# A change to a kernel

A Trainium2 kernel in raw Bass. Each change is traced through the code before it is run; then its result is given, and at the end why.

## The inputs

From the reference program:

~~~python
kernel_name = 'mk_adaln_ffn_d1_seqx_r4_d3d012'
_drawn_inputs = setup_inputs
def setup_inputs(seed: int=0):
    np.random.seed(seed)
    _w = jnp.asarray
    def _rec_inputs():
        import jax
        import jax.numpy as jnp
        _rk = jax.random.key(seed)
        x = -1.394e-06 + 0.9999 * jax.random.normal(jax.random.fold_in(_rk, 1), (4, 512, 512), jnp.float32)
        _lenS = 512 - jax.random.randint(jax.random.fold_in(_rk, 7), (4,), 0, max(1, 512 // 4) + 1, jnp.int32)
        _lenS2 = 512 - jax.random.randint(jax.random.fold_in(_rk, 8), (4,), 0, max(1, 512 // 4) + 1, jnp.int32)
        cond_2048 = -0.00499425 + 1.0058 * jax.random.normal(jax.random.fold_in(_rk, 11), (4, 512), jnp.float32)
        return (x, cond_2048)
    x, cond_2048 = _rec_inputs()
    def _L0_cond_setup():
        import jax, jax.numpy as jnp
        import numpy as np
        B, T, D = (16, 128, 512)
        key = jax.random.key(seed)
        k0, k1, k2, k3 = jax.random.split(key, 4)
        scale = 1.0 / np.sqrt(D)
        return {'initial_state': jax.random.normal(k0, (B, D), jnp.float32), 'inputs': jax.random.normal(k1, (B, T, D), jnp.float32), 'W_ih': jax.random.normal(k2, (D, 3 * D), jnp.float32) * scale, 'W_hh': jax.random.normal(k3, (D, 3 * D), jnp.float32) * scale, 'b_ih': jnp.zeros((3 * D,), jnp.float32), 'b_hh': jnp.zeros((3 * D,), jnp.float32)}
    _L0_cond_all = _L0_cond_setup()
    _L0_cond_in = {k: v for k, v in _L0_cond_all.items() if k in ('W_ih', 'W_hh', 'b_ih', 'b_hh')}
    del _L0_cond_all
    def _L0_ffn_setup():
        import jax, jax.numpy as jnp
        import numpy as np
        B, T, D, E, H = (4, 512, 512, 4, 2048)
        TOPK = 2
        CAPACITY_FACTOR = 1
        key = jax.random.key(seed)
        k0, k1, k2, k3 = jax.random.split(key, 4)
        x = jax.random.normal(k0, (B, T, D), dtype=jnp.float32)
        Wg = jax.random.normal(k1, (D, E), dtype=jnp.float32) * 0.02
        bg = jnp.zeros((E,), dtype=jnp.float32)
        W1 = jax.random.normal(k2, (E, D, H), dtype=jnp.float32) * (1.0 / np.sqrt(D))
        W2 = jax.random.normal(k3, (E, H, D), dtype=jnp.float32) * (1.0 / np.sqrt(H))
        return {'x': x, 'Wg': Wg, 'bg': bg, 'W1': W1, 'W2': W2}
    _L0_ffn_all = _L0_ffn_setup()
    _L0_ffn_in = {k: v for k, v in _L0_ffn_all.items() if k in ('Wg', 'bg', 'W1', 'W2')}
    del _L0_ffn_all
    return {'x': x, 'cond_2048': cond_2048, 'L0_cond_W_ih': _L0_cond_in['W_ih'], 'L0_cond_W_hh': _L0_cond_in['W_hh'], 'L0_cond_b_ih': _L0_cond_in['b_ih'], 'L0_cond_b_hh': _L0_cond_in['b_hh'], 'L0_ffn_Wg': _L0_ffn_in['Wg'], 'L0_ffn_bg': _L0_ffn_in['bg'], 'L0_ffn_W1': _L0_ffn_in['W1'], 'L0_ffn_W2': _L0_ffn_in['W2']}
def setup_inputs(seed=0):
    import zlib
    import numpy as np
    out = dict(_drawn_inputs(seed))
    spreads = {'L0_cond_b_ih': (0.0, 0.1), 'L0_cond_b_hh': (0.0, 0.1), 'L0_ffn_bg': (0.0, 0.1)}
    factors = {'cond_2048': 3.948}
    for name, (base, spread) in spreads.items():
        noise = np.random.default_rng([zlib.crc32(name.encode()), seed]).standard_normal(out[name].shape)
        drawn = base * np.exp(spread * noise) if base else spread * noise
        out[name] = jnp.asarray(drawn.astype(out[name].dtype))
    for name, factor in factors.items():
        out[name] = (out[name] * factor).astype(out[name].dtype)
    return out
~~~

## The kernel

This version passes the check below. Parts that the changes do not touch are left out, as marked.

~~~python
from contextlib import ExitStack
import numpy as np
import concourse.bass as bass
from concourse import mybir
ALU = mybir.AluOpType
ACT = mybir.ActivationFunctionType
AX = mybir.AxisListType
RMAX = bass.bass_isa.ReduceOp.max
F32 = mybir.dt.float32
F16 = mybir.dt.float16
BF16 = mybir.dt.bfloat16
I32 = mybir.dt.int32
P = 128
SEG = 16
BURN = 8
ROUGH = 20
# ... lines 17 to 20 left out
WHH, STATE, W1, W2, WIH, XS, BIAS = range(7)
SEARCH_BITS = 3
SEARCH_PASSES = 10
def gru_moe(nc, x, x_t, cond_t, w_ih, w_hh, b_ih, b_hh, wg, bg, w1, w2, hs_rows, out):
    NB, T, D = x.shape
    N = NB * T
    E, _, H = w1.shape
    CAP = N // E
    L = T // SEG
    COLS = NB * SEG
    KD = D // P
    KH = H // P
    NT = N // P
    NG = CAP // P
    ROW = D + E
    GCOLS = 512
    NC_ = N // GCOLS
    STEPS_C = GCOLS // COLS
    NCAND = 2 ** SEARCH_BITS
    GI_RING = 3
    assert 2 * COLS == P and KD == 4 and NC_ == 4 and STEPS_C == BURN == 8 and NG == 4 and E == 4
    with ExitStack() as ctx:
        def sb(name, shape, dt=F32):
            return ctx.enter_context(nc.sbuf_tensor(name, shape, dt))
        def sem(name):
            return ctx.enter_context(nc.semaphore(name))
        ps = ctx.enter_context(nc.psum_tensor("ps", [P, 8, 512], F32))
        big = sb("big", [P, 3 * KD * N])
        wa = sb("wa", [P, KD * H])
        wb = sb("wb", [P, KD * 3 * D])
        hx = sb("hx", [P, (L + 1) * KD * COLS])
# ... lines 52 to 55 left out
        WM = KD * H
        w_parts = {W1: big[:, 0:WM].bitcast(F16).rearrange("p (i m) -> p i m", i=2),
                   W2: big[:, WM:2 * WM].bitcast(F16).rearrange("p (i m) -> p i m", i=2)}
# ... lines 59 to 69 stand in the diff
        wih_sb = big[:, 1 * CHUNK_GI:2 * CHUNK_GI].rearrange("p (k m) -> p k m", k=KD)
        whh_sb = big[:, 2 * CHUNK_GI:3 * CHUNK_GI].rearrange("p (k m) -> p k m", k=KD)
# ... lines 72 to 79 stand in the diff
        x_parts = hx[:, 0:KD * N].bitcast(F16).rearrange("p (n i k c) -> p n i k c", n=NC_, i=2, k=KD)
        hs = hx[:, :].rearrange("p (k l c) -> p k l c", l=L + 1, k=KD)
        hs_s = hx[:, :].rearrange("p (k l b s) -> p k l b s", k=KD, l=L + 1, s=SEG)
        HID_RING = 4
# ... lines 84 to 89 stand in the diff
            return wa[:, gone[0] - n:gone[0]]
        rz = gru_tmp(2 * KD * COLS).rearrange("p (j g c) -> p j g c", j=KD, g=2)
        rn = gru_tmp(KD * COLS).rearrange("p (j c) -> p j c", j=KD)
        cand_in = gru_tmp(KD * COLS).rearrange("p (j c) -> p j c", j=KD)
# ... lines 94 to 96 left out
        assert gone[0] <= KD * H
        ocand = sb("ocand", [P, KD, COLS])
        ocand_s = ocand[:, :, :].rearrange("p j (b s) -> p j b s", s=SEG)
        halves = sb("halves", [P, 2, KD, 2, COLS], F16)
# ... lines 101 to 108 stand in the diff
        onesb = sb("onesb", [P, P], BF16)
        before = sb("before", [P, P], BF16)
        same = sb("same", [P, P], BF16)
# ... lines 112 to 118 left out
        peak = sb("peak", [P, 8])
        peak_all = sb("peak_all", [P, 8])
        scale = sb("scale", [P, 8])
        unscale = sb("unscale", [P, 8])
        un_gi = sb("un_gi", [P, 1])
# ... lines 124 to 129 stand in the diff
        chunk_peak = sb("chunk_peak", [P, 4])
        x_peak = sb("x_peak", [P, 6])
# ... lines 132 to 138 left out
        worst = sb("worst", [P, 4])
        flag = sb("flag", [P, SEG + 1], I32)
        lg = sb("lg", [P, NT, E])
# ... lines 142 to 145 left out
        prob = sb("prob", [P, NT, E])
        score = sb("score", [P, E, NT])
        steps_i = sb("steps_i", [P, SEARCH_PASSES, NCAND], I32)
# ... lines 149 to 151 left out
        gt = sb("gt", [P, E, NT], BF16)
        eqp = sb("eqp", [P, E, 2 * NT], BF16)
# ... lines 154 to 160 stand in the diff
        p_out = sb("p_out", [P, NG])
        turn = sb("turn", [P, KD, P + E])
        turn_ps = ps[:, :, 0:2 * (P + E)].rearrange("p (n b) (k c) -> p n b k c", b=2, k=2)
        gate_ps = ps[:, 0:4, 0:3 * COLS].rearrange("p j (g c) -> p j g c", g=3)
# ... lines 165 to 177 stand in the diff
        block = ctx.enter_context(nc.Block())
        whh_src = w_hh.rearrange("(k p) m -> p k m", p=P)
        wih_src = w_ih.rearrange("(k p) m -> p k m", p=P)
# ... lines 181 to 187 stand in the diff
        INJECT = 2
        ORDER = ((INJECT, 0, 0), (INJECT, 1, 0), (HIGH, 1, 0), (INJECT, 2, 0), (HIGH, 0, 0), (HIGH, 2, 0),
                 (INJECT, 3, 0), (HIGH, 0, 1), (HIGH, 1, 1), (LOW, 1, 0), (HIGH, 2, 1), (LOW, 2, 0),
# ... lines 191 to 201 left out
        CHUNK_ORDER = (3, 0, 1, 2)
# ... lines 203 to 224 left out
        MADE_ROUND, STEPS_ROUND = KD * (L + 1), KD * L
        FIRST = BURN + L
        MADE_F, LOWS_F, STEPS_F = made(FIRST), lows(FIRST), KD * FIRST
        @block.sync
        def _(sp):
# ... lines 230 to 235 left out
            for n in range(1, NC_ - 1):
                sp.dma_start(xT[:, n, :, :], x_t[:, CHUNK_ORDER[n], :, :]).then_inc(S["x_loaded"][n - 1], 16)
            for k in range(2):
                sp.dma_start(xT[:, NC_ - 1, 2 * k:2 * k + 2, :], x_t[:, CHUNK_ORDER[NC_ - 1], 2 * k:2 * k + 2, :]
                             ).then_inc(S["x_loaded"][NC_ - 2 + k], 16)
            for k in range(KD):
                sp.dma_start(whh_sb[:, k, :], whh_src[:, k, :]).then_inc(S["whh_loaded"][k], 16)
# ... lines 243 to 252 stand in the diff
                    src = w_src[which][bass.ds(e, 1), :, c]
                    if which == W1:
                        src = src.rearrange("o p h -> (o p) h")
                    else:
# ... lines 257 to 275 stand in the diff
            def bank_free(t):
                if t >= 8:
                    pe.wait_ge(S["gi_kept"], t - 7 if t < 16 else t - 3)
            for k in range(KD):
                if k % 2 == 0:
                    pe.wait_ge(S["first_loaded"][k // 2], 32)
                for m in range(4):
                    mm = pe.matmul(ps[:, gi_bank(m), :], wih_sb[:, k, m * P:(m + 1) * P], x_first[:, k, :],
# ... lines 284 to 369 left out
            def run(base, low_base, steps):
                for c in range(NC_):
                    with pe.Fori(0, STEPS_C // 2) as i:
                        for u in range(2):
                            done = KD * STEPS_C * c + 4 * u
                            gates(u, c, bass.ds(2 * COLS * i + u * COLS, COLS), base + 8 * i + done,
# ... lines 376 to 387 stand in the diff
                    go = pe.value_load(flag[0:1, bass.ds(r, 1)])
                    with pe.If(go > 0):
# ... lines 390 to 406 stand in the diff
                    mm = pe.matmul(ps[:, 6, 0:E * NCAND], onesb[:, :], above[:, n, :, :].rearrange("p e c -> p (e c)"),
                                   start=(n == 0), stop=(n == NT - 1))
                mm.then_inc(S["total_mm"], 1)
            def earlier_count(bank, maskp, more):
# ... lines 411 to 416 left out
                mm = pe.matmul(o, first_step[:, :], maskp[:, :, NT:2 * NT], start=False, stop=not more)
                if more:
                    for n in range(NT):
                        mm = pe.matmul(o, onesb[:, :], gt[:, :, n:n + 1].to_broadcast([P, E, NT]), start=False,
# ... lines 421 to 424 left out
            pe.wait_ge(S["sel_ready"], 1)
            earlier_count(7, selp, False).then_inc(S["pos_mm"], 1)
# ... lines 427 to 439 stand in the diff
                    mm.then_inc(S["tok_turned"], 1)
            def expert(e, last):
                pe.wait_ge(S["tokT_ready"], NG * e + NG)
                pe.wait_ge(S["w_low"], 4 * CHUNKS * e + 2 * CHUNKS)
                for m in range(KH):
                    if m >= 2:
                        pe.wait_ge(S["hid_made"], KH * e + m - 1)
                    for k in range(KD):
                        for n, (w, t) in enumerate(PRODUCTS):
                            mm = pe.matmul(ps[:, m % 2, :], w1p[:, w, k, m * P:(m + 1) * P], tokT[:, t, k, :],
# ... lines 450 to 454 left out
                for g in range(NG):
                    if g >= 2:
                        pe.wait_ge(S["y_ready"], NG * e + g - 1)
                    for k in range(KH):
                        if g == 0:
                            pe.wait_ge(S["hid_ready"], KH * e + k + 1)
                        for n, (w, h) in enumerate(PRODUCTS):
                            mm = pe.matmul(ps[:, 2 + g % 2, :], hid[:, h, k, g * P:(g + 1) * P], w2p[:, w, k, :],
                                           start=(k == 0 and n == 0), stop=(k == KH - 1 and n == 2))
# ... lines 464 to 469 stand in the diff
                expert(e, False)
            expert(E - 1, True)
        @block.scalar
        def _(act):
# ... lines 474 to 554 left out
                    x_high(i // STEPS_C + 1, i % STEPS_C)
            def run(steps, n):
# ... lines 557 to 562 stand in the diff
            with act.If(more > 0):
                with act.Fori(0, SEG - 1) as r:
                    act.wait_ge(S["flag_ready"], r + 1)
                    act.sem_inc(S["act_waited"], 1)
# ... lines 567 to 577 stand in the diff
                if c == 0:
                    act.wait_ge(S["w_scaled"], order + 1)
                act.activation(w_parts[which][:, HIGH, c * CHUNK:(c + 1) * CHUNK], stage[:, c * CHUNK:(c + 1) * CHUNK],
                               ACT.Copy, scale=scale[:, which:which + 1]).then_inc(S["w_high"], 1)
# ... lines 582 to 586 left out
            def hidden(e):
                for m in range(KH):
                    act.wait_ge(S["ffn1_mm"], KH * e + m + 1)
                    if m >= HID_RING:
                        act.wait_ge(S["hid_ready"], KH * e + m - HID_RING + 1)
                    act.activation(hid_full[:, m % HID_RING, :], ps[:, m % 2, :], ACT.Gelu,
                                   scale=un_hid_in[:, 0:1]).then_inc(S["hid_made"], 1)
                    act.wait_ge(S["hid_made"], KH * e + m + 1)
                    act.activation(hid[:, HIGH, m, :], hid_full[:, m % HID_RING, :], ACT.Copy,
# ... lines 596 to 603 stand in the diff
                for c in range(CHUNKS):
                    w_high(W1, c, 2 * e + 2)
# ... lines 606 to 608 left out
        def _(pool):
# ... lines 610 to 616 left out
            pool.affine_select(out=columns, in_=columns, compare_op=ALU.is_ge, fill=1.0, base=-COLS,
                               pattern=[[0, 2], [-1, COLS]], channel_multiplier=1).then_inc(S["pool_consts"], 1)
            pool.wait_ge(S["pool_consts"], 3)
            pool.memset(before[0:COLS, :], 0.0).then_inc(S["pool_consts"], 1)
            pool.wait_ge(S["pool_consts"], 4)
# ... lines 622 to 630 stand in the diff
            pool.iota(tok_id[0:COLS, :], [[2, NT]], base=0, channel_multiplier=L,
                      allow_small_or_imprecise_dtypes=True).then_inc(S["consts_pool"], 1)
            pool.wait_ge(S["consts_pool"], 4)
            pool.memset(earlier[:, :, :], 0.0).then_inc(S["pool_consts"], 1)
            pool.wait_ge(S["pool_consts"], 6)
# ... lines 636 to 644 left out
                pool.tensor_tensor(turn[:, k, 0:P], ident[:, :], ident[:, :], ALU.mult).then_inc(S["turn_ready"], 1)
# ... lines 646 to 649 left out
                        pool.sem_inc(S["pool_waited"], 1)
                    pool.tensor_tensor(zh[:, j, :], rz[:, j, 1, :], before(j), ALU.mult).then_inc(S["zh_done"], 1)
# ... lines 652 to 654 left out
                        pool.sem_inc(S["pool_waited"], 1)
# ... lines 656 to 670 left out
            for i in range(FIRST + L):
                step(held(i), held(i + 1), 1 - i % 2, KD * i, i >= ROUGH - 1)
            def run(steps):
# ... lines 674 to 679 stand in the diff
            with pool.If(more > 0):
                with pool.Fori(0, SEG - 1) as r:
                    pool.wait_ge(S["flag_ready"], r + 1)
                    pool.sem_inc(S["pool_waited"], 1)
# ... lines 684 to 686 left out
            def gather(e):
                pool.wait_ge(S["idx_ready"], e + 1)
                pool.sem_inc(S["pool_waited"], 1)
# ... lines 690 to 696 stand in the diff
                pool.indirect_dma_start(
                    out=out.rearrange("b t d -> (b t) d"),
                    out_offset=bass.IndirectOffsetOnAxis(ap=idx_out[:, g:g + 1], axis=0),
                    in_=y[:, g, :], in_offset=None, compute_op=ALU.add).then_inc(S["scattered"], 16)
            def peak_of(which, order):
                pool.wait_ge(S["w_peak"], order + 1)
                pool.sem_inc(S["pool_waited"], 1)
# ... lines 704 to 710 stand in the diff
            with pool.Fori(0, E - 1) as e:
                pool.wait_ge(S["latched"], e + 1)
                pool.sem_inc(S["pool_waited"], 1)
# ... lines 714 to 723 left out
        def _(dve):
# ... lines 725 to 730 left out
            dve.sem_inc(S["rn_done"], KD)
# ... lines 732 to 738 left out
            def link(ins):
                link_n[0] += 1
                ins.then_inc(S["chain"], 1)
                dve.wait_ge(S["chain"], link_n[0])
# ... lines 743 to 764 left out
            dve.tensor_copy(turn[:, :, P:P + E], wg_sb[:, :, :]).then_inc(S["turn_ready"], 1)
# ... lines 766 to 922 left out
                dve.sem_inc(S["low_ready"], KD)
# ... lines 924 to 960 left out
            def check(count):
                if POOL_LOWS:
# ... lines 963 to 985 stand in the diff
                    go = dve.value_load(flag[0:1, bass.ds(r, 1)])
# ... lines 987 to 993 stand in the diff
                for c in range(CHUNKS):
# ... lines 995 to 1005 stand in the diff
                dve.wait_ge(S["w_peak_all"], order + 1)
                dve.tensor_scalar(peak_all[:, col], peak_all[:, col], 1e-30, None, ALU.max).then_inc(S["prep"], 1)
                dve.wait_ge(S["prep"], PREPS * order + 1)
                dve.tensor_scalar(unscale[:, col].bitcast(I32), peak_all[:, col].bitcast(I32), 0x7F800000, None,
                                  ALU.bitwise_and).then_inc(S["prep"], 1)
                dve.wait_ge(S["prep"], PREPS * order + 2)
                dve.tensor_scalar(scale[:, col].bitcast(I32), unscale[:, col].bitcast(I32), -1.0,
                                  float((254 + SCALE_TO) << 23), ALU.mult, ALU.add)
                dve.tensor_scalar(unscale[:, col].bitcast(I32), unscale[:, col].bitcast(I32),
                                  -float(SCALE_TO << 23), None, ALU.add).then_inc(S["prep"], 1)
                dve.wait_ge(S["prep"], PREPS * order + 3)
            def w1_scales(order):
                dve.tensor_tensor(un_hid_in[:, :], unscale[:, W1:W1 + 1], unscale[:, STATE:STATE + 1], ALU.mult)
                dve.scalar_tensor_tensor(hid_scale[:, :], scale[:, W1:W1 + 1], HIDDEN_TO, scale[:, STATE:STATE + 1],
                                         ALU.mult, ALU.mult).then_inc(S["prep"], 1)
                dve.wait_ge(S["prep"], PREPS * order + 4)
                dve.sem_inc(S["w_scaled"], 1)
# ... lines 1023 to 1026 left out
                dve.sem_inc(S["w_scaled"], 1)
            def w_low(which, c, order):
                dve.wait_ge(S["w_high"], CHUNKS * order + c + 1)
                cols = slice(c * CHUNK, (c + 1) * CHUNK)
                dve.scalar_tensor_tensor(w_parts[which][:, LOW, cols], stage[:, cols], scale[:, which:which + 1],
                                         w_parts[which][:, HIGH, cols], ALU.mult, ALU.subtract).then_inc(S["w_low"], 2)
            dve.wait_ge(S["consts_pool"], 5)
            for v in range(2):
                dve.tensor_copy(same[v * COLS:(v + 1) * COLS, 0:COLS], ident[v * COLS:(v + 1) * COLS, v * COLS:(v + 1) * COLS])
                dve.tensor_copy(same[v * COLS:(v + 1) * COLS, COLS:P], ident[v * COLS:(v + 1) * COLS, v * COLS:(v + 1) * COLS])
            link(dve.memset(first_step[:, :], 0.0))
# ... lines 1038 to 1050 stand in the diff
            dve.tensor_tensor(cmp5[:, :, :, :], other, mine, ALU.is_equal)
            link(dve.tensor_reduce(lmax[:, :], lg[:, :, :], AX.X, ALU.max))
            link(dve.tensor_tensor(cmp5[:, :, :, :], cmp5[:, :, :, :],
                                   earlier[:, :, :].unsqueeze(1).to_broadcast([P, NT, E, E]), ALU.mult))
            dve.tensor_tensor(lg[:, :, :], lg[:, :, :], lmax[:, :].unsqueeze(2).to_broadcast([P, NT, E]),
# ... lines 1056 to 1088 stand in the diff
                                         ALU.mult).then_inc(S["chain"], 1)
# ... lines 1090 to 1117 stand in the diff
            def tokens_low(e):
                for g in range(NG):
                    dve.wait_ge(S["tok_high"], NG * e + g + 1)
# ... lines 1121 to 1136 left out
            def first_product(e, last):
                for m in range(KH):
                    hidden_low(e, m)
                    if m < 4 and not last:
                        one_hot(e + 1, range(4 * m, 4 * m + 4))
                    if m in W2_SPLIT_AT:
# ... lines 1143 to 1151 stand in the diff
            w2_scales(1)
            with dve.Fori(0, E - 1) as e:
# ... lines 1154 to 1201 left out
    shape = inputs['x'].shape
# ... lines 1203 to 1208 left out
~~~

## The check

Each version is built for the chip and then run in the instruction-level simulator with its race detector on. The run must end, and the outputs must be finite and agree with the reference within bounds. A version can fail by a data race, a semaphore race, a deadlock, NaN or inf, wrong values, a read of memory that it has not written, or a refusal by the build. The simulator fills memory that was never written with NaN and refuses most reads of bytes that still belong to an earlier tile.

## Change 1, to the kernel above

~~~diff
--- before.py
+++ after.py
@@ -59,11 +59,10 @@
         w1p = w_parts[W1].rearrange("p i (k h) -> p i k h", k=KD)
         w2p = w_parts[W2].rearrange("p i (k d) -> p i k d", k=KH)
         hid = big[:, 2 * WM:3 * WM].bitcast(F16).rearrange("p (i k c) -> p i k c", i=2, k=KH)
-        later = [WM]
+        later = [2 * WM]
         def take(n):
             later[0] += n
             return big[:, later[0] - n:later[0]]
-        rows = take(NT * ROW).rearrange("p (n d) -> p n d", n=NT)
         cmp4 = take(NT * E * E).rearrange("p (n e f) -> p n e f", n=NT, e=E)
         cmp5 = take(NT * E * E).rearrange("p (n e f) -> p n e f", n=NT, e=E)
         above = take(E * NCAND * NT // 2).bitcast(BF16).rearrange("p (n e c) -> p n e c", e=E, c=NCAND)
@@ -72,8 +71,6 @@
         stage = wa[:, :]
         CHUNKS, CHUNK = 4, WM // 4
         whh_parts = wa[:, 0:KD * 3 * D].bitcast(F16).rearrange("p (k i m) -> p k i m", k=KD, i=2)
-        slots = wb[:, 0:NT * CAP // 2].bitcast(F16).rearrange("p (n c) -> p n c", n=NT)
-        tokT = wb[:, NT * CAP // 2:NT * CAP // 2 + KD * CAP].bitcast(F16).rearrange("p (i k c) -> p i k c", i=2, k=KD)
         wih_parts = wb[:, :].bitcast(F16).rearrange("p (i k m) -> p i k m", i=2, k=KD)
         x_first = wa[:, KD * 3 * D:KD * 4 * D].rearrange("p (k c) -> p k c", k=KD)
         xT = hx[:, 0:KD * N].rearrange("p (n k c) -> p n k c", n=NC_, k=KD)
@@ -84,6 +81,10 @@
         tokrow = hx[:, 0:NG * ROW].rearrange("p (g d) -> p g d", g=NG)
         y = hx[:, NG * ROW:NG * (ROW + D)].rearrange("p (g d) -> p g d", g=NG)
         hid_full = hx[:, NG * (ROW + D):NG * (ROW + D) + HID_RING * CAP].rearrange("p (m c) -> p m c", m=HID_RING)
+        tokT = hx[:, NG * (ROW + D) + HID_RING * CAP:NG * (ROW + D) + HID_RING * CAP + KD * CAP].bitcast(F16).rearrange(
+            "p (i k c) -> p i k c", i=2, k=KD)
+        def rows(n):
+            return hs[:, :, 2 * n + 1:2 * n + 3, :].rearrange("p (b k) l c -> p b k (l c)", b=2)
         gone = [KD * 3 * D]
         def gru_tmp(n):
             gone[0] += n
@@ -101,8 +102,6 @@
         halves_s = halves[:, :, :, :, :].rearrange("p d k i (b s) -> p d k i b s", s=SEG)
         diag = sb("diag", [P, P], BF16)
         carried = sb("carried", [P, 2, KD, COLS])
-        gap = wb[:, 0:KD * COLS]
-        gap_s = gap.rearrange("p (k b s) -> p k b s", k=KD, s=SEG)
         assert later[0] <= 3 * KD * N
         ident = sb("ident", [P, P])
         ones = sb("ones", [P, P])
@@ -124,6 +123,10 @@
         gi_scale = sb("gi_scale", [P, 1])
         bias_gi = sb("bias_gi", [P, 8])
         gi_full = sb("gi_full", [P, GI_RING, GCOLS])
+        slots = gi_full[:, 0:2, :].rearrange("p r c -> p (r c)").bitcast(F16).rearrange("p (n c) -> p n c", n=NT)
+        first_w1 = ((3, 0, gi_full[:, :, :].rearrange("p r c -> p (r c)")),
+                    (3, GI_RING * GCOLS, carried[:, :, :, :].rearrange("p i k c -> p (i k c)"))) + tuple(
+            (c, 0, wb[:, c * H:(c + 1) * H]) for c in range(3))
         bsum_g = sb("bsum_g", [P, 12])
         warm = sb("warm", [P, 1])
         bias_room = sb("bias_room", [P, 1])
@@ -154,7 +157,12 @@
         selp = sb("selp", [P, E, 2 * NT], BF16)
         fits = sb("fits", [P, E, NT], BF16)
         pos = sb("pos", [P, E, NT])
-        slot_no = sb("slot_no", [P, CAP], F16)
+        slot_no = sb("slot_no", [P, P], F16)
+        group_no = sb("group_no", [P, NG])
+        pos_in = sb("pos_in", [P, E, NT])
+        group = sb("group", [P, E, NT])
+        in_group = sb("in_group", [P, E, NT, NG], F16)
+        tok_group = sb("tok_group", [P, E, NT, NG], F16)
         tok_id = sb("tok_id", [P, NT], F16)
         idx = sb("idx", [P, NG], I32)
         idx_out = sb("idx_out", [P, NG], I32)
@@ -165,13 +173,15 @@
         names = """small_loaded out_init consts_pool consts_dve bias_ready
              gi_mm gi_high gi_low gi_kept diag_ready sig_done gates_known gi_known x_known wih_high wih_split whh_high x_high x_split peak_ready peak_known chain whh_ready zh_done warmed high_ready state_done low_ready last_low_ready gates_mm rn_done
             candin_ready tanh_done ocand_done start_saved check_a worst_ready worst_mm flag_ready
-            gru_over turned probs_in rows_copied rows_stored steps_made exp_in exp_done
+            gru_over turned probs_in probs_stored group_made rows_copied rows_stored steps_made exp_in exp_done
             above_ready turn_ready shares_added chunk_peaks total_mm masks_ready eq_mm sel_ready pos_mm pos_ready slots_ready list_mm idx_ready
-            gathered tok_turned tokT_ready ffn1_mm hid_ready ffn2_mm y_ready scattered latched w_peak w_peak_all w_scaled w_high w_low prep hid_made hid_high y_scaled tok_high
-            tables sp_waited pool_waited dve_waited pe_waited act_waited pool_consts""".split()
+            tok_turned tokT_ready ffn1_mm hid_ready ffn2_mm y_ready scattered latched w_peak w_peak_all w_scaled w_high w_low prep hid_made hid_high y_scaled tok_high
+            tables again first_high first_low first_peaks sp_waited pool_waited dve_waited pe_waited act_waited pool_consts""".split()
         S = {name: sem(name) for name in names}
         S["stage_loaded"] = [sem(f"stage_loaded_{c}") for c in range(4)]
         S["wih_loaded"] = [sem(f"wih_loaded_{g}") for g in range(3)]
+        S["first_w1_loaded"] = [sem(f"first_w1_loaded_{n}") for n in range(len(first_w1))]
+        S["gathered"] = [sem(f"gathered_{g}") for g in range(NG)]
         S["first_loaded"] = [sem(f"first_loaded_{k}") for k in range(2)]
         S["whh_loaded"] = [sem(f"whh_loaded_{k}") for k in range(KD)]
         S["x_loaded"] = [sem(f"x_loaded_{n}") for n in range(1, NC_ + 1)]
@@ -181,7 +191,6 @@
         w_src = {W1: w1.rearrange("e (c p) h -> e p c h", p=P),
                  W2: w2.rearrange("e (c k p) d -> e p c k d", p=P, c=CHUNKS)}
         rows_dst = hs_rows.rearrange("(c n v) d -> v c n d", v=2, c=COLS)
-        ROWS_B = 4
         HIGH, LOW = 0, 1
         W2_SPLIT_AT = (4, 6, 8, 10)
         PRODUCTS = ((HIGH, HIGH), (HIGH, LOW), (LOW, HIGH))
@@ -243,10 +252,15 @@
             for k in range(KD):
                 sp.wait_ge(S["whh_loaded"][k], 16)
             sp.dma_start(out.rearrange("b t d -> (b t) d"), x.rearrange("b t d -> (b t) d")).then_inc(S["out_init"], 16)
+            sp.wait_ge(S["gi_kept"], 12 * NC_)
+            sp.wait_ge(S["gi_low"], 8 * NC_)
+            sp.wait_ge(S["zh_done"], KD * FIRST)
+            for n, (c, start, dst) in enumerate(first_w1):
+                sp.dma_start(dst, w_src[W1][0, :, c, start:start + dst.shape[1]]).then_inc(S["first_w1_loaded"][n], 16)
             sp.wait_ge(S["gru_over"], 1)
             def load(which, e, fetched):
                 for c in range(CHUNKS):
-                    if not (isinstance(fetched, int) and fetched == 0):
+                    if not (isinstance(fetched, int) and fetched == 1):
                         sp.wait_ge(S["w_low"], 2 * CHUNKS * fetched + (2 * c + 2 - 2 * CHUNKS))
                         sp.sem_inc(S["sp_waited"], 1)
                     dst = stage[:, c * CHUNK:(c + 1) * CHUNK]
@@ -257,19 +271,21 @@
                         src = src.rearrange("o p k d -> (o p) k d")
                         dst = dst.rearrange("p (k d) -> p k d", d=D)
                     sp.dma_start(dst, src).then_inc(S["stage_loaded"][c], 16)
-            load(W1, 0, 0)
+            for k in range(KD):
+                for v in range(2):
+                    sp.dma_start(rows_dst[v, :, :, k * P:(k + 1) * P],
+                                 hs[v * COLS:(v + 1) * COLS, k, 1:L + 1, :].rearrange("p (n l) c -> p n (l c)", l=2)
+                                 ).then_inc(S["rows_stored"], 16)
             sp.wait_ge(S["probs_in"], 1)
-            for n in range(0, NT, ROWS_B):
-                sp.wait_ge(S["rows_copied"], n + ROWS_B)
-                for v in range(2):
-                    sp.dma_start(rows_dst[v, :, n:n + ROWS_B], rows[v * COLS:(v + 1) * COLS, n:n + ROWS_B, :]
-                                 ).then_inc(S["rows_stored"], 16)
+            for v in range(2):
+                sp.dma_start(rows_dst[v, :, :, D:ROW], prob[v * COLS:(v + 1) * COLS, :, :]).then_inc(S["probs_stored"], 16)
             load(W2, 0, 1)
             with sp.Fori(1, E) as e:
                 load(W1, e, 2 * e)
                 load(W2, e, 2 * e + 1)
             sp.wait_ge(S["out_init"], 16)
-            sp.wait_ge(S["rows_stored"], 32 * (NT // ROWS_B))
+            sp.wait_ge(S["rows_stored"], 32 * KD)
+            sp.wait_ge(S["probs_stored"], 32)
             sp.wait_ge(S["scattered"], 16 * NG * E)
         @block.tensor
         def _(pe):
@@ -376,12 +392,31 @@
                                   low_base + 8 * i + done, steps + 8 * i + done)
             def any_apart(count):
                 pe.wait_ge(S["worst_ready"], count)
-                pe.matmul(ps[0:1, 4, 0:1], worst[:, 2:3], ones[:, 0:1], start=True, stop=True).then_inc(S["worst_mm"], 1)
+                pe.matmul(ps[0:1, 7, 511:512], worst[:, 2:3], ones[:, 0:1], start=True, stop=True).then_inc(S["worst_mm"], 1)
+            def states_of(n, k):
+                return hs[:, k, 2 * n + 1:2 * n + 3, :].rearrange("p l c -> p (l c)")
+            def turn_states(n, before):
+                if n >= 4 or before:
+                    pe.wait_ge(S["rows_copied"], before + max(n - 3, 0))
+                    pe.wait_ge(S["shares_added"], before + max(n - 3, 0))
+                for k in range(KD):
+                    mm = pe.matmul(turn_ps[:, n % 4, k // 2, k % 2, :], states_of(n, k), turn[:, k, :], start=True, stop=True)
+                mm.then_inc(S["turned"], 1)
+            pe.wait_ge(S["turn_ready"], KD + 1)
+            pe.wait_ge(S["rn_done"], STEPS_F + STEPS_ROUND + KD)
+            for n in range(3):
+                turn_states(n, 0)
             any_apart(1)
             pe.wait_ge(S["flag_ready"], 1)
+            for n in range(3, NT):
+                if n == NT - 1:
+                    pe.wait_ge(S["state_done"], STEPS_F + STEPS_ROUND - KD * (ROUGH - 1))
+                turn_states(n, 0)
             pe.sem_inc(S["pe_waited"], 1)
             more = pe.value_load(flag[0:1, 0:1])
             with pe.If(more > 0):
+                pe.wait_ge(S["rows_copied"], NT)
+                pe.wait_ge(S["shares_added"], NT)
                 with pe.Fori(0, SEG - 1) as r:
                     pe.wait_ge(S["flag_ready"], r + 1)
                     pe.sem_inc(S["pe_waited"], 1)
@@ -390,17 +425,9 @@
                         run(r * MADE_ROUND + (MADE_F + MADE_ROUND), r * MADE_ROUND + (LOWS_F + MADE_ROUND),
                             r * STEPS_ROUND + (STEPS_F + STEPS_ROUND))
                         any_apart(r + 2)
-            def states_of(n, k):
-                return hs[:, k, 2 * n + 1:2 * n + 3, :].rearrange("p l c -> p (l c)")
-            pe.wait_ge(S["gru_over"], 1)
-            pe.wait_ge(S["turn_ready"], KD + 1)
-            for n in range(NT):
-                if n >= 4:
-                    pe.wait_ge(S["rows_copied"], n - 3)
-                    pe.wait_ge(S["shares_added"], n - 3)
-                for k in range(KD):
-                    mm = pe.matmul(turn_ps[:, n % 4, k // 2, k % 2, :], states_of(n, k), turn[:, k, :], start=True, stop=True)
-                mm.then_inc(S["turned"], 1)
+                pe.wait_ge(S["again"], 1)
+                for n in range(NT):
+                    turn_states(n, NT)
             with pe.Fori(0, SEARCH_PASSES) as i:
                 pe.wait_ge(S["above_ready"], i + 1)
                 for n in range(NT):
@@ -427,13 +454,13 @@
             def token_list(e):
                 for n in range(NT):
                     pe.wait_ge(S["slots_ready"], NT * e + n + 1)
-                    for g in range(NG):
-                        mm = pe.matmul(ps[:, 6, g:g + 1], slots[:, n, g * P:(g + 1) * P], tok_id[:, n:n + 1],
-                                       start=(n == 0 and g == 0), stop=(n == NT - 1), skip_group_check=True)
+                    mm = pe.matmul(ps[:, 6, 0:NG], slots[:, n, :],
+                                   tok_group[:, bass.ds(e, 1), n, :].rearrange("p o g -> p (o g)"),
+                                   start=(n == 0), stop=(n == NT - 1))
                 mm.then_inc(S["list_mm"], 1)
             def turn_tokens(e):
-                pe.wait_ge(S["gathered"], 16 * NG * e + 16 * NG)
                 for g in range(NG):
+                    pe.wait_ge(S["gathered"][g], 16 * e + 16)
                     for k in range(KD):
                         mm = pe.transpose(ps[:, 4 + g, k * P:(k + 1) * P], tokrow[:, g, k * P:(k + 1) * P],
                                           ident[:, :])
@@ -464,6 +491,7 @@
                     mm.then_inc(S["ffn2_mm"], 1)
                     if g == 1 and not last:
                         turn_tokens(e + 1)
+            pe.wait_ge(S["group_made"], 1)
             token_list(0)
             turn_tokens(0)
             with pe.Fori(0, E - 1) as e:
@@ -557,6 +585,15 @@
                 with act.Fori(0, n // 2) as i:
                     for u in range(2):
                         step(steps + 8 * i + 4 * u)
+            def copy_rows(n):
+                act.copy(rows(n), turn_ps[:, n % 4, :, :, 0:P]).then_inc(S["rows_copied"], 1)
+            for n in range(NT):
+                act.wait_ge(S["turned"], n + 1)
+                act.wait_ge(S["shares_added"], n + 1)
+                if n == NT - 1:
+                    act.wait_ge(S["low_ready"], LOWS_F + 2 * MADE_ROUND)
+                copy_rows(n)
+            act.activation(worst[:, 3:4], ones[:, 0:1], ACT.Exp).then_inc(S["tables"], 1)
             act.wait_ge(S["flag_ready"], 1)
             act.sem_inc(S["act_waited"], 1)
             more = act.value_load(flag[0:1, 0:1])
@@ -567,11 +604,12 @@
                     go = act.value_load(flag[0:1, bass.ds(r, 1)])
                     with act.If(go > 0):
                         run(r * STEPS_ROUND + (STEPS_F + STEPS_ROUND), L)
-            for n in range(NT):
-                act.wait_ge(S["turned"], n + 1)
-                act.wait_ge(S["shares_added"], n + 1)
-                act.copy(rows[:, n, 0:D].rearrange("p (b k c) -> p b k c", b=2, k=2), turn_ps[:, n % 4, :, :, 0:P]
-                         ).then_inc(S["rows_copied"], 1)
+                act.wait_ge(S["again"], 1)
+                for n in range(NT):
+                    act.wait_ge(S["turned"], NT + n + 1)
+                    act.wait_ge(S["shares_added"], NT + n + 1)
+                    copy_rows(n)
+                act.activation(worst[:, 3:4], ones[:, 0:1], ACT.Exp).then_inc(S["tables"], 1)
             act.wait_ge(S["exp_in"], 1)
             act.activation(prob[:, :, :], lg[:, :, :], ACT.Exp).then_inc(S["exp_done"], 1)
             def w_high(which, c, order):
@@ -596,8 +634,11 @@
                                    scale=hid_scale[:, 0:1]).then_inc(S["hid_high"], 1)
                     if m in W2_SPLIT_AT:
                         w_high(W2, W2_SPLIT_AT.index(m), 2 * e + 1)
-            for c in range(CHUNKS):
-                w_high(W1, c, 0)
+            act.wait_ge(S["w_scaled"], 1)
+            for c, start, src in first_w1:
+                act.activation(w1p[:, HIGH, c, start:start + src.shape[1]], src, ACT.Copy,
+                               scale=scale[:, W1:W1 + 1]).then_inc(S["first_high"], 1)
+            act.sem_inc(S["w_high"], CHUNKS)
             tokens_high(0)
             with act.Fori(0, E - 1) as e:
                 hidden(e)
@@ -622,9 +663,11 @@
             pool.affine_select(out=columns[0:COLS], in_=columns[0:COLS], compare_op=ALU.is_ge, fill=1.0, base=0,
                                pattern=[[0, 2], [-1, COLS]], channel_multiplier=1).then_inc(S["consts_pool"], 1)
             pool.wait_ge(S["consts_pool"], 2)
-            pool.iota(slot_no[:, :], [[1, CAP]], base=0, channel_multiplier=0,
+            pool.iota(slot_no[:, :], [[1, P]], base=1, channel_multiplier=0,
                       allow_small_or_imprecise_dtypes=True).then_inc(S["consts_pool"], 1)
             pool.wait_ge(S["consts_pool"], 3)
+            pool.iota(group_no[:, :], [[1, NG]], base=0, channel_multiplier=0,
+                      allow_small_or_imprecise_dtypes=True)
             pool.iota(tok_id[:, :], [[2, NT]], base=1 - COLS * L, channel_multiplier=L,
                       allow_small_or_imprecise_dtypes=True).then_inc(S["pool_consts"], 1)
             pool.wait_ge(S["pool_consts"], 5)
@@ -674,6 +717,7 @@
                 with pool.Fori(0, L // 2) as i:
                     for u in range(2):
                         step(kept(2 * i + u), kept(2 * i + (u + 1)), 1 - u, steps + 8 * i + 4 * u, True)
+            pool.partition_all_reduce(peak_all[:, BIAS:BIAS + 1], peak[:, BIAS:BIAS + 1], P, RMAX).then_inc(S["peak_known"], 1)
             pool.wait_ge(S["flag_ready"], 1)
             pool.sem_inc(S["pool_waited"], 1)
             more = pool.value_load(flag[0:1, 0:1])
@@ -690,7 +734,7 @@
                 for g in range(NG):
                     pool.indirect_dma_start(
                         out=tokrow[:, g, :], out_offset=None, in_=hs_rows,
-                        in_offset=bass.IndirectOffsetOnAxis(ap=idx[:, g:g + 1], axis=0)).then_inc(S["gathered"], 16)
+                        in_offset=bass.IndirectOffsetOnAxis(ap=idx[:, g:g + 1], axis=0)).then_inc(S["gathered"][g], 16)
             def scatter(e, g):
                 pool.wait_ge(S["y_ready"], NG * e + g + 1)
                 pool.sem_inc(S["pool_waited"], 1)
@@ -704,7 +748,8 @@
                 pool.partition_all_reduce(peak_all[:, which:which + 1], peak[:, which:which + 1], P, RMAX
                                           ).then_inc(S["w_peak_all"], 1)
             peak_of(W1, 0)
-            pool.wait_ge(S["rows_stored"], 32 * (NT // ROWS_B))
+            pool.wait_ge(S["rows_stored"], 32 * KD)
+            pool.wait_ge(S["probs_stored"], 32)
             pool.wait_ge(S["out_init"], 16)
             gather(0)
             peak_of(W2, 1)
@@ -963,23 +1008,41 @@
                     dve.wait_ge(S["low_ready"], count * MADE_ROUND + (LOWS_F + MADE_ROUND))
                 dve.wait_ge(S["state_done"], count * STEPS_ROUND + (STEPS_F + STEPS_ROUND - KD * (ROUGH - 1)))
                 for k in range(KD):
-                    dve.tensor_tensor(gap_s[:, k, :, 0:SEG - 1], hs_s[:, k, L, :, 0:SEG - 1], hs_s[:, k, 0, :, 1:SEG],
+                    dve.tensor_tensor(ocand_s[:, k, :, 0:SEG - 1], hs_s[:, k, L, :, 0:SEG - 1], hs_s[:, k, 0, :, 1:SEG],
                                       ALU.subtract)
                 dve.tensor_reduce(worst[:, 1:2], hs[:, :, L, :], AX.XY, ALU.max, apply_absolute_value=True
                                   ).then_inc(S["check_a"], 2)
                 dve.wait_ge(S["check_a"], 4 * count + 2)
-                dve.tensor_reduce(worst[:, 0:1], gap_s[:, :, :, 0:SEG - 1], AX.XYZ, ALU.max, apply_absolute_value=True
+                dve.tensor_reduce(worst[:, 0:1], ocand_s[:, :, :, 0:SEG - 1], AX.XYZ, ALU.max, apply_absolute_value=True
                                   ).then_inc(S["check_a"], 1)
                 dve.wait_ge(S["check_a"], 4 * count + 3)
                 dve.scalar_tensor_tensor(worst[:, 2:3], worst[:, 1:2], TOL, worst[:, 0:1],
                                          ALU.mult, ALU.is_lt).then_inc(S["worst_ready"], 1)
                 next_start(count)
+            def read_flag(count):
                 dve.wait_ge(S["worst_mm"], count + 1)
-                dve.tensor_copy(flag[0:1, bass.ds(count, 1)], ps[0:1, 4, 0:1]).then_inc(S["check_a"], 1)
+                dve.tensor_copy(flag[0:1, bass.ds(count, 1)], ps[0:1, 7, 511:512]).then_inc(S["check_a"], 1)
                 dve.wait_ge(S["check_a"], 4 * count + 4)
                 dve.sem_inc(S["dve_waited"], 1)
+            def share(n, before):
+                dve.wait_ge(S["turned"], before + n + 1)
+                dve.tensor_reduce(lg[:, n, :], turn_ps[:, n % 4, :, :, P:P + E].rearrange("p b k e -> p e b k"), AX.XY,
+                                  ALU.add).then_inc(S["shares_added"], 1)
+            def first_peak(n):
+                dve.wait_ge(S["first_w1_loaded"][n], 16)
+                dve.tensor_reduce(x_peak[:, n:n + 1], first_w1[n][2], AX.X, ALU.max,
+                                  apply_absolute_value=True).then_inc(S["first_peaks"], 1)
+            PEAKS_AT = {2: 0, 5: 2, 8: 3, 11: 4, 13: 1}
             check(0)
-            dve.sem_inc(S["flag_ready"], 1)
+            for n in range(NT):
+                share(n, 0)
+                if n == 1:
+                    read_flag(0)
+                    dve.sem_inc(S["flag_ready"], 1)
+                if n in PEAKS_AT:
+                    first_peak(PEAKS_AT[n])
+            dve.wait_ge(S["first_peaks"], len(first_w1))
+            dve.tensor_reduce(peak[:, W1:W1 + 1], x_peak[:, 0:len(first_w1)], AX.X, ALU.max).then_inc(S["w_peak"], 1)
             more = dve.value_load(flag[0:1, 0:1])
             with dve.If(more > 0):
                 with dve.Fori(0, SEG - 1) as r:
@@ -987,7 +1050,13 @@
                     with dve.If(go > 0):
                         run(r * STEPS_ROUND + (STEPS_F + STEPS_ROUND))
                         check(r + 1)
+                        read_flag(r + 1)
                     dve.sem_inc(S["flag_ready"], 1)
+                dve.sem_inc(S["again"], 1)
+                for n in range(NT):
+                    share(n, NT)
+                dve.wait_ge(S["rows_copied"], 2 * NT)
+            dve.wait_ge(S["rows_copied"], NT)
             dve.sem_inc(S["gru_over"], 1)
             PREPS = 4
             def find_peak(which, order):
@@ -995,11 +1064,11 @@
                     chunk_max(which, c, order)
                 whole_max(which, order)
             def chunk_max(which, c, order):
-                dve.wait_ge(S["stage_loaded"][c], 16 * order + 16)
+                dve.wait_ge(S["stage_loaded"][c], 16 * order)
                 dve.tensor_reduce(chunk_peak[:, c:c + 1], stage[:, c * CHUNK:(c + 1) * CHUNK], AX.X, ALU.max,
                                   apply_absolute_value=True).then_inc(S["chunk_peaks"], 1)
             def whole_max(which, order):
-                dve.wait_ge(S["chunk_peaks"], CHUNKS * order + CHUNKS)
+                dve.wait_ge(S["chunk_peaks"], CHUNKS * order)
                 dve.tensor_reduce(peak[:, which:which + 1], chunk_peak[:, :], AX.X, ALU.max).then_inc(S["w_peak"], 1)
             def set_scale(which, order):
                 col = slice(which, which + 1)
@@ -1038,13 +1107,6 @@
             dve.tensor_copy(first_step[0:COLS, COLS:P], ident[0:COLS, 0:COLS])
             mine = lg[:, :, :].unsqueeze(3).to_broadcast([P, NT, E, E])
             other = lg[:, :, :].unsqueeze(2).to_broadcast([P, NT, E, E])
-            for n in range(NT):
-                dve.wait_ge(S["turned"], n + 1)
-                dve.tensor_reduce(lg[:, n, :], turn_ps[:, n % 4, :, :, P:P + E].rearrange("p b k e -> p e b k"), AX.XY,
-                                  ALU.add).then_inc(S["shares_added"], 1)
-                if n % 4 == 3 and n < NT - 1:
-                    chunk_max(W1, n // 4, 0)
-            dve.wait_ge(S["shares_added"], NT)
             link(dve.scalar_tensor_tensor(lg[:, :, :], lg[:, :, :], unscale[:, STATE:STATE + 1],
                                           bg_sb[:, :].unsqueeze(1).to_broadcast([P, NT, E]), ALU.mult, ALU.add))
             dve.tensor_tensor(cmp4[:, :, :, :], other, mine, ALU.is_gt)
@@ -1056,33 +1118,33 @@
                               ALU.subtract).then_inc(S["exp_in"], 1)
             link(dve.tensor_tensor(cmp4[:, :, :, :], cmp4[:, :, :, :], cmp5[:, :, :, :], ALU.add))
             link(dve.tensor_reduce(rank[:, :, :], cmp4[:, :, :, :], AX.X, ALU.add))
-            chunk_max(W1, 3, 0)
-            whole_max(W1, 0)
             dve.wait_ge(S["exp_done"], 1)
-            set_scale(W1, 0)
-            w1_scales(0)
             link(dve.scalar_tensor_tensor(prob[:, :, :], rank[:, :, :], 2.0, prob[:, :, :], ALU.is_lt, ALU.mult))
             link(dve.tensor_reduce(wsum[:, :], prob[:, :, :], AX.X, ALU.add))
             link(dve.reciprocal(wsum[:, :], wsum[:, :]))
             link(dve.tensor_tensor(prob[:, :, :], prob[:, :, :], wsum[:, :].unsqueeze(2).to_broadcast([P, NT, E]),
                                    ALU.mult))
+            dve.sem_inc(S["probs_in"], 1)
             dve.tensor_copy(score[:, :, :], prob[:, :, :].rearrange("p n e -> p e n"))
             link(dve.memset(thr[:, :], 0.0))
-            dve.tensor_copy(rows[:, :, D:ROW], prob[:, :, :]).then_inc(S["probs_in"], 1)
+            FIRST_PIECES = tuple((n, at) for n, (c, start, src) in enumerate(first_w1) for at in range(0, src.shape[1], GCOLS))
+            def first_low(i):
+                n, at = FIRST_PIECES[i]
+                c, start, src = first_w1[n]
+                cols = slice(start + at, start + at + GCOLS)
+                dve.wait_ge(S["first_high"], n + 1)
+                dve.scalar_tensor_tensor(w1p[:, LOW, c, cols], src[:, at:at + GCOLS], scale[:, W1:W1 + 1],
+                                         w1p[:, HIGH, c, cols], ALU.mult, ALU.subtract).then_inc(S["first_low"], 1)
             base = link_n[0]
-            def search(i, chunk):
+            def search(i, work):
                 dve.tensor_tensor(trial[:, :, :], thr[:, :].bitcast(I32).unsqueeze(2).to_broadcast([P, E, NCAND]),
-                                  steps_i[:, bass.ds(i, 1), :].to_broadcast([P, E, NCAND]),
+                                  steps_i[:, i:i + 1, :].to_broadcast([P, E, NCAND]),
                                   ALU.bitwise_or).then_inc(S["chain"], 1)
                 dve.wait_ge(S["chain"], 3 * i + (base + 1))
                 dve.tensor_tensor(above[:, :, :, :], prob[:, :, :].unsqueeze(3).to_broadcast([P, NT, E, NCAND]),
                                   trial[:, :, :].bitcast(F32).unsqueeze(1).to_broadcast([P, NT, E, NCAND]),
                                   ALU.is_ge).then_inc(S["above_ready"], 1)
-                if chunk is not None:
-                    dve.wait_ge(S["w_high"], chunk + 1)
-                    cols = bass.ds(i * (CHUNK // 2), CHUNK // 2)
-                    dve.scalar_tensor_tensor(w_parts[W1][:, LOW, cols], stage[:, cols], scale[:, W1:W1 + 1],
-                                             w_parts[W1][:, HIGH, cols], ALU.mult, ALU.subtract).then_inc(S["w_low"], 1)
+                work()
                 dve.wait_ge(S["total_mm"], i + 1)
                 dve.scalar_tensor_tensor(keep[:, :, :], ps[:, 6, 0:E * NCAND].rearrange("p (e c) -> p e c", e=E),
                                          float(CAP), trial[:, :, :].bitcast(F32), ALU.is_ge,
@@ -1090,28 +1152,44 @@
                 dve.wait_ge(S["chain"], 3 * i + (base + 2))
                 dve.tensor_reduce(thr[:, :], keep[:, :, :], AX.X, ALU.max).then_inc(S["chain"], 1)
                 dve.wait_ge(S["chain"], 3 * i + (base + 3))
-            with dve.Fori(0, CHUNKS) as c:
-                for u in range(2):
-                    search(2 * c + u, c)
-            for i in range(2 * CHUNKS, SEARCH_PASSES):
-                search(i, None)
+            EARLY = SEARCH_PASSES - 4
+            search(0, lambda: set_scale(W1, 0))
+            search(1, lambda: w1_scales(0))
+            search(2, lambda: None)
+            search(3, lambda: None)
+            for i in range(EARLY):
+                search(4 + i, lambda: first_low(i))
             link_n[0] += 3 * SEARCH_PASSES
             thr_b = thr[:, :].unsqueeze(2).to_broadcast([P, E, NT])
             ps7 = ps[:, 7, 0:E * NT].rearrange("p (e n) -> p e n", e=E)
             dve.tensor_tensor(gt[:, :, :], score[:, :, :], thr_b, ALU.is_gt)
             link(dve.tensor_tensor(eqp[:, :, NT:2 * NT], score[:, :, :], thr_b, ALU.is_equal))
             dve.sem_inc(S["masks_ready"], 1)
+            first_low(EARLY)
+            first_low(EARLY + 1)
+            first_low(EARLY + 2)
             dve.wait_ge(S["eq_mm"], 1)
             link(dve.scalar_tensor_tensor(fits[:, :, :], ps7, float(CAP), eqp[:, :, NT:2 * NT], ALU.is_lt, ALU.mult))
             link(dve.tensor_tensor(selp[:, :, NT:2 * NT], fits[:, :, :], gt[:, :, :], ALU.add))
             dve.sem_inc(S["sel_ready"], 1)
+            first_low(EARLY + 3)
             dve.wait_ge(S["pos_mm"], 1)
             link(dve.scalar_tensor_tensor(pos[:, :, :], ps7, 1.0, selp[:, :, NT:2 * NT], ALU.add, ALU.mult))
-            link(dve.tensor_scalar(pos[:, :, :], pos[:, :, :], -1.0, None, ALU.add))
+            link(dve.tensor_scalar(group[:, :, :], pos[:, :, :], float(P + 1), None, ALU.is_ge))
+            for g in range(2, NG):
+                link(dve.scalar_tensor_tensor(group[:, :, :], pos[:, :, :], float(g * P + 1), group[:, :, :],
+                                              ALU.is_ge, ALU.add))
+            link(dve.scalar_tensor_tensor(pos_in[:, :, :], group[:, :, :], -float(P), pos[:, :, :], ALU.mult, ALU.add))
             def one_hot(e, blocks):
                 for n in blocks:
-                    dve.tensor_scalar(slots[:, n, :], slot_no[:, :], pos[:, bass.ds(e, 1), n:n + 1].rearrange("p o n -> p (o n)"),
+                    dve.tensor_scalar(slots[:, n, :], slot_no[:, :], pos_in[:, bass.ds(e, 1), n:n + 1].rearrange("p o n -> p (o n)"),
                                       None, ALU.is_equal).then_inc(S["slots_ready"], 1)
+            def make_groups():
+                link(dve.tensor_tensor(in_group[:, :, :, :], group[:, :, :].unsqueeze(3).to_broadcast([P, E, NT, NG]),
+                                       group_no[:, :].unsqueeze(1).unsqueeze(1).to_broadcast([P, E, NT, NG]), ALU.is_equal))
+                dve.tensor_tensor(tok_group[:, :, :, :], in_group[:, :, :, :],
+                                  tok_id[:, :].unsqueeze(1).unsqueeze(3).to_broadcast([P, E, NT, NG]), ALU.mult
+                                  ).then_inc(S["group_made"], 1)
             def make_idx(e):
                 dve.wait_ge(S["list_mm"], e + 1)
                 dve.tensor_copy(idx[:, :], ps[:, 6, 0:NG]).then_inc(S["idx_ready"], 1)
@@ -1143,9 +1221,16 @@
                         w_low(W2, W2_SPLIT_AT.index(m), 2 * e + 1)
                     if m == 12 and not last:
                         make_idx(e + 1)
+            make_groups()
             one_hot(0, range(NT))
             make_idx(0)
-            find_peak(W2, 1)
+            for i in range(EARLY + 4, len(FIRST_PIECES)):
+                first_low(i)
+            dve.wait_ge(S["first_low"], len(FIRST_PIECES))
+            dve.sem_inc(S["w_low"], 2 * CHUNKS)
+            for c in range(CHUNKS):
+                chunk_max(W2, c, 1)
+            whole_max(W2, 1)
             tokens_low(0)
             latch(0)
             set_scale(W2, 1)
~~~

### Trace

1. Hunks in order.
 - `later` starts at 2*WM, and `rows` in `big` is dropped.
 - `slots`, `tokT` and `gap` leave `wb`. `tokT` goes to `hx`, `rows(n)` becomes a view of `hs`, `slots` goes to `gi_full`, the check gap goes to `ocand`.
 - `first_w1` puts W1 of expert 0 in `gi_full`, `carried` and `wb`.
 - New small tiles: `group_no`, `pos_in`, `group`, `in_group`, `tok_group`.
 - Semaphores: `probs_stored`, `group_made`, `again`, `first_*`, and `gathered` per group.
 - SP: early W1 loads, stores from `hs`, probabilities stored apart.
 - PE: state turning before the check, flag product moved to bank 7 column 511, token list with N=4.
 - ACT: copies back into `hs`, first W1 highs.
 - Pool: iotas, an added `partition_all_reduce` on BIAS.
 - DVE: shares, peaks, search unrolled, one-hot split by group.

2. Sizes. N=2048, T=512, L=32, COLS=64, KD=4, NT=16, CAP=512, WM=8192. `big` has 3*4*2048=24576 words. `hid` takes 2*WM to 3*WM, and `take` now also starts at 2*WM=16384. cmp4 is 256 words, cmp5 256, `above` 16*32/2=256, so they alias `hid`. `hid` is first written by `hidden_low`/`hidden(0)` after `tokens_high(0)`, which needs the gather, which needs list and search. cmp and `above` are dead by then: the last `total_mm` precedes `pos`. Closed.

3. Does `whh_sb`, also at big[2*CHUNK_GI:], or the gi chunks hold live data when W1 highs write big[0:WM]? `first_high` waits `w_scaled` 1, sent by `w1_scales(0)` in `search(1)`, after `gru_over`. The gates are over by then.

4. `hx`: (33)*4*64=8448 words. tokrow 4*516=2064; y ends 4*(516+512)=4112; hid_full ends 4112+2048=6160; tokT ends 6160+2048=8208. It fits. tokrow is written by gather(0), after `rows_stored` 128, so the stores from `hs` have read. tokT is written by `tokens_high`, after the gather. Closed.

5. `rows(n)` = hs[:, :, 2n+1:2n+3, :], rearranged `"p (b k) l c -> p b k (l c)"`, b=2, k=2: [P,2,2,128]. hs strides: k 33*64, l 64, c 1, so (l c) merges. The source `turn_ps[:, n%4, :, :, 0:P]` is [P,2,2,128]. The write is in place over the same states the matmul of n read; `turned` n+1 comes after all four, and in-order matmul completion covers them. Does another reader need the states overwritten? `check(0)` reads hs l=L and l=0. l=32 is row n=15 (steps 31,32). ACT waits `low_ready` LOWS_F+2*MADE_ROUND before n=15. `next_start` presumably writes l=0 and makes those lows; its read of l=L is held by that. But check's own reads of hs L by DVE precede `next_start` on DVE, and increments in order of completion there cover them.

6. Repair round: `If more>0`, with hs holding transposed rows in l=1..32, the run starts again from l=0. When a round recomputes, all l=1..32 are rewritten. Steps read held/kept(l) for l from 0 up. Is l=0 kept? rows never writes l=0. `halves` holds the high/low of the start. `carried` however is overwritten by `first_w1[1]`: SP loads it after `zh_done` KD*FIRST. FIRST=BURN+L=40; the initial loop runs range(FIRST+L)=72 steps, all on `held`. From step 40 on it uses `hs`. But held(40) may be hs l=0. The zh of step 39 reads held(39); step 39's ocand/state write goes to held(40), which might be `carried` or hs. The `held` lines are left out.

7. The schedule: 72 steps, first pass 40, second pass 32 writing hs l=1..32. So does pass 1 end with a start copied from l=L, and is that in `carried`? With `held(i)` for i<40 the ring of two; the state written at step 39 lands in held(40). If held(40) is hs index 0, `carried` is dead after zh of step 39 and the state subtraction reading it. If passes 1 kept only the last state (held = carried ring for i<40), the start of pass 2 must be shifted by segment, from held(40) into hs[0] by `next_start`-like code, which would read `carried[0]` after step 39's `zh_done`. That would race with the DMA. SP's wait is `zh_done` KD*FIRST: zh of steps 0..39 done, that is the state of step 39 not yet finished. Can `zh_done` 160 be reached with a reader of `carried` pending? The state of step 39 is zh + something, written to held(40). If this is `carried`, the DMA overwrites it at once. The choice of exactly KD*FIRST suggests held(40) is in hs; deciding lines are left out.

8. gi_full and wb loads. `gi_kept` 12*NC_=48 and `gi_low` 8*NC_=32: gi_full readers and the gi matmuls done, so `wih_parts` in `wb` is finished if `gi_kept` follows every gi matmul. `gi_low` counts the lows of r,z chunks, 8 per column chunk. Each gi_kept needs gi_mm, so wb reads ended. gi_full has 3*512=1536 words; `carried` 2*4*64=512; sum 2048=H. Columns 0..1535 and 1536..2047 of chunk 3. The `wb` pieces are 3*2048=6144=KD*3*D. Fits.
 `src.shape` of `w_src[W1][0, :, c, start:...]` is [P, cols], as `dst`. Legal.

9. `slots` reuse: gi_full[:,0:2,:] = 1024 words = 2048 fp16 = 16*128. It aliases the first 1024 columns of piece 0, and `one_hot(0)` writes it before the remaining `first_low`s. FIRST_PIECES: piece 0 gives indices 0,1,2 (at 0,512,1024), piece 1 index 3, pieces 2..4 four each: 4..15, total 16. EARLY=6: searches do 0..5, then 6,7,8, then 9; after `one_hot`, 10..15. The pieces reading gi_full (0..2) are done and long followed on DVE; ACT's high of piece 0 was waited by `first_high` 1. Closed.

10. `first_low` to `w_low`: `dve.sem_inc(w_low, 8)` after a wait for `first_low` 16. Passing counts: `load(W2,0,1)` now skips its wait since fetched==1; `stage` is `wa`, free after `gru_over` (probs_in follows). stage_loaded for W2,0 is the first: 16*order with order 1 = 16. Later orders 2 → 32: `load(W1,1,2)` is second. Consistent. `chunk_peaks` 4*order = 4 likewise. `load` for fetched 2 waits `w_low` 16+2c+2-8=10+2c: 8 from the first plus 2 from W2. Closed. On `w_high`, `act.sem_inc(CHUNKS)` issues after the activations but may fire before they complete; readers of W1 high by PE wait `w_low` 8, after all `first_low`, each waiting `first_high`. W2's `w_low` waits `w_high` 4+c+1, which needs its own copies. Closed.

11. Flag product at ps[0:1,7,511:512]. turn_ps with b=2: banks 2n',2n'+1, columns 0:264. Column 511 of bank 7 avoids the bytes, but bank 7 belongs to slot n%4=3. Issue order: turns 0..2 (banks 0..5), `any_apart(1)` on bank 7, then `flag_ready`, then turn 3. DVE reads the flag before `flag_ready`, so turn 3 does not meet it. ACT copying banks 0..5 meanwhile touches others; DVE share 0,1 then flag, serial. In the rounds, gates use banks 0..3 and possibly more; the wait on `rows_copied` NT and `shares_added` NT precedes.
 Do the first turns into banks 0..5 meet gate readers? PE waits `rn_done` STEPS_F+STEPS_ROUND+KD, all steps' rn with the preset KD. Sigmoid reads preceded rn. Turn n reads states 2n+1,2n+2, up to 6 for n=2; are those high states done? State 6 long before the last rn. Up to n=14: states 29,30. State 30 is needed by step 30's gates, done. n=15 waits `state_done`. If inc is on PE's ordering only, rn_done of the last step implies its gates read highs of state 31. Closed.

12. Share and copy on the same bank: both read PSUM from ACT and DVE. ACT waits `shares_added` n+1 before copy n; DVE's share n+1 is another bank pair. Turn n waits `rows_copied` n-3. Closed. In the round path, `before`=NT: rows_copied 16+0 for n<4, and 16+n-3. ACT waits turned 16+n+1. Closed. `again` rises by DVE after the loop; PE and ACT each wait 1.

13. Does ACT's `rows(n)` for n=15 wait suffice in the no-repair path where `next_start` reads l=L? Its `low_ready` count LOWS_F+2*MADE_ROUND: `check` waits count*MADE_ROUND+(LOWS_F+MADE_ROUND) first, and next_start raises KD. MADE_ROUND=KD*33, so 2*MADE_ROUND would need LOWS_F+264, while the final loop gives LOWS_F plus one round's 132 including the start? `lows` and `made` definitions are left out; `run(0)` on PE uses low base LOWS_F+MADE_ROUND for its own round r=0, whose first state is next_start's. If LOWS_F counts through step FIRST, pass 2 adds 32*KD for states 1..32 and the start KD: base LOWS_F+MADE_ROUND before the round-0 start means LOWS_F excludes something. The check waits LOWS_F+MADE_ROUND before starting; `next_start` adds KD, giving LOWS_F+MADE_ROUND+KD, which is 128 short of LOWS_F+2*MADE_ROUND unless the printed units differ.

14. Correction: the ROUGH steps differ between `lows(FIRST)` and the rest. In `check` the first wait sits under `if POOL_LOWS`; with count 0 it is LOWS_F+MADE_ROUND, yet nothing printed shows LOWS_F counts from a base that includes pass 2's lows. `lows(i)` may be clipped at ROUGH, smaller, with two MADE_ROUND per pass (for instance Pool raising by two). The run bases use `r*MADE_ROUND` for both, so one round is one MADE_ROUND: 132 = 33 states*4. Round r=0's start makes counts base+1..base+4 if gates wait base+KD*... The author's 2*MADE_ROUND could be met only if `next_start` raised a whole further round. Under a Pool-less reading with dve increments of unequal size (`ins.then_inc(..., 2)`), this cannot be settled from printed lines, and the same ACT wait would block every run, a gross failure that a first test would show.

15. `list` values: pos (1-based) minus 128*group gives 1..128; `slot_no` base 1; unselected pos 0 gives group 0, pos_in 0, no match. `tok_group` = in_group*tok_id; one fp16 factor up to 2047 exact. `group_no` iota has no semaphore, but a later Pool increment is waited: `make_groups` follows waits on consts_pool 5, and Pool's tok_id wait goes through `pool_consts` 5 after it; the cores are not held together between instructions, as the Trainium skill states for GpSimd, though each later semaphore completes on all eight cores in sequence. Closed. The `in_group` link precedes `tok_group`; PE waits `group_made`.

16. `partition_all_reduce` of BIAS was possibly moved; its inc `peak_known` has unseen counterparts. If Pool already reduced BIAS earlier, the result equals the old one. A late extra rise by one meets no printed wait. It writes peak_all[BIAS] while DVE may read it only before. PSUM is not touched.

17. `rows_stored` DMA: `hs[v*64.., k, 1:33, :].rearrange("p (n l) c -> p n (l c)", l=2)` gives [64,16,128]; the destination slice matches. Column order: copy block (b,k) = hs index 2b+k, feature (2b+k)*128. Partition token order v,c as before. gru_over waits `rows_copied` 16 before SP stores. probs_in is a bare `sem_inc` after a linked op. Closed.

18. Weighing: sizes, aliases and counts close; the riskiest access is the `carried` load, held by `zh_done`, and the ACT wait on `low_ready`, whose base is hidden. Neither is shown to fail, so the forecast is a pass with residual doubt, a race over `carried` or a hang being the alternatives.

Verdict before the run: it passes the check (chance of passing: 66 in 100).

### Result

The version deadlocked.

~~~text
DeadlockException: Deadlock detected!
simulate(): machine quiescent with 40 timeline(s) still parked — deadlock:
  core 0 I-12629: parked on SemWait { wait: SyncWait { sync_type: semaphore, id: 149, ant_name: Some("above_ready"), wait_mode: sem_ge_reg, wait_value: None, wait_reg: Some("PE_tmp_12626") }, receive_overhead_ns: 29 }
~~~

## Trying a fix

Step 13 found it: `LOWS_F + 2 * MADE_ROUND` likely lies 128 beyond what `next_start(0)` leaves. ACT parks before copy 15, `rows_copied` stays 15, DVE never reaches `search(0)`, and PE parks on `above_ready`. `flag_ready` 1 marks the check's end without that hidden base.

~~~diff
--- before.py
+++ after.py
@@ -592,5 +592,5 @@
                 act.wait_ge(S["shares_added"], n + 1)
                 if n == NT - 1:
-                    act.wait_ge(S["low_ready"], LOWS_F + 2 * MADE_ROUND)
+                    act.wait_ge(S["flag_ready"], 1)
                 copy_rows(n)
             act.activation(worst[:, 3:4], ones[:, 0:1], ACT.Exp).then_inc(S["tables"], 1)
~~~

DVE raises `flag_ready` after `check(0)`, whose last call is `next_start(0)`, and after `read_flag(0)` waits for its copy. So copy 15 follows DVE's reads of the last state. Turn 3 already needs this count, so no cycle arises, and later raises come from DVE in order. The doubt is what the hang hid: the new aliases and the token list, which have not run to the end. Chance of passing: 70 in 100.

The patched version passed the check.

The run confirms that the replaced wait hung the program and that nothing that ran behind it fails in the simulator; the patched version was not run on a chip. The patch cures the fault and gives up no overlap: copy 15 waits for `turned` 16, and PE issues turn 3 only after `flag_ready` 1, so the new wait adds no order. The figure 128 rests on the left-out `next_start`, and no run measured it.

## Why change 1 failed

The rule that decides is plain from the code: a wait above every count reachable before the waiting engine acts never ends. `check(0)`, before any repair round, waits for LOWS_F + MADE_ROUND. LOWS_F + 2 * MADE_ROUND is the threshold of `check(1)`, at the end of repair round 0, and that round needs ACT's own `run`, which stands behind the wait. Before the change ACT copied after its repair block, with no wait on `low_ready` there. A chip would hang too; the Trainium skill's page on hangs lists unsatisfiable semaphore waits as a usual cause.

The trace in hindsight. Step 13 reached the shortfall. Step 14 then undid it, supposing "two MADE_ROUND per pass" and an unequal increment, and excusing the wait as "a gross failure that a first test would show", which is no evidence.

The printed code made the case. PE's `run` bases and the thresholds of `check` both rise by one `MADE_ROUND` a round, so LOWS_F+264 belongs to the end of round 0. ACT's place in front of `act.wait_ge(S["flag_ready"], 1)` shows that ACT's part of round 0, which that count needs, cannot have begun.

Step 5 had leaned on the same wait ("held by that") without counting it, though step 11 had in hand what already holds copy 15: the flag is read before turn 3. Step 18's "counts close" passes over the gap of step 13.

The worry over `carried` in steps 6 and 7 stayed open. The patched version keeps that load and its `zh_done` wait, and it ran clean in the simulator.

To carry over. When a change adds a wait on a counter that work behind the wait also raises, as the repair rounds do here, compute the highest value reachable before the waiting engine itself must act, and compare it with the threshold; a shortfall found on paper is the finding.
